# A change to a kernel

A Trainium2 kernel in raw Bass. Each change is traced through the code before it is run; then its result is given, and at the end why.

## The inputs

From the reference program:

~~~python
kernel_name = 'mk_recurrent_d2_jaxref_r8_7eb036'
~~~

The reference program's inputs, by name, type and shape:

~~~text
L0_attn_x: float32 [32, 256, 128]
L0_attn_Wq: float32 [128, 128]
L0_attn_Wk: float32 [128, 128]
L0_attn_Wv: float32 [128, 128]
L0_attn_Wo: float32 [128, 128]
L0_ffn_centroids: float32 [8, 128]
L0_ffn_ln_g: float32 [8, 128]
L0_ffn_ln_b: float32 [8, 128]
L0_ffn_W1: float32 [8, 128, 512]
L0_ffn_b1: float32 [8, 512]
L0_ffn_W2: float32 [8, 512, 128]
L0_ffn_b2: float32 [8, 128]
L1_attn_w_r: float32 [128, 128]
L1_attn_w_k: float32 [128, 128]
L1_attn_w_v: float32 [128, 128]
L1_attn_w_g: float32 [128, 128]
L1_attn_w_o: float32 [128, 128]
L1_attn_time_maa_k: float32 [128]
L1_attn_time_maa_v: float32 [128]
L1_attn_time_maa_r: float32 [128]
L1_attn_time_maa_g: float32 [128]
L1_attn_time_decay: float32 [16]
L1_attn_time_faaaa: float32 [16]
L1_attn_ln_g: float32 [128]
L1_attn_ln_b: float32 [128]
L1_ffn_gate_w: float32 [128, 8]
L1_ffn_gate_b: float32 [8]
L1_ffn_w1: float32 [8, 128, 512]
L1_ffn_b1: float32 [8, 512]
L1_ffn_w2: float32 [8, 512, 128]
L1_ffn_b2: float32 [8, 128]
~~~

## The kernel

This version passes the check below. Parts that the changes do not touch are left out, as marked.

~~~python
from collections import namedtuple
from contextlib import ExitStack
import concourse.bass as bass
from concourse import mybir
ALU = mybir.AluOpType
ACT = mybir.ActivationFunctionType
F32 = mybir.dt.float32
I32 = mybir.dt.int32
U32 = mybir.dt.uint32
AX = mybir.AxisListType
P = 128
B, L, D = 32, 256, 128
TOK = B * L
NT = TOK // P
GT = 4
G = NT // GT
GW = GT * P
E, F = 8, 512
FC = F // P
HEADS, HN = 16, 8
SLOT = 256
HALVES = SLOT // P
CHOICES = (1, 2)
TILES = tuple(TOK * c // SLOT + E - 1 for c in CHOICES)
MAXT = max(TILES)
THR = TOK // SLOT
ROW = D + 2
NO_TOKEN = 2 * TOK
# ... lines 29 to 34 stand in the diff
HUGE = 3.0e38
ENGINES = 5
# ... lines 37 to 40 left out
CREDIT = 2
# ... lines 42 to 44 left out
C_LNB = C_LNG + E
C_CENT = C_LNB + E
# ... lines 47 to 49 left out
class Steps:
    def __init__(self, sem, per=0):
        self.sem, self.per, self.base, self.n = sem, per, 0, 0
    def at(self, i):
        assert self.n in (0, self.per), (self.n, self.per)
        self.base, self.n = i * self.per, 0
    def one(self):
        self.n += 1
        return 1
    def all(self):
        return self.base + self.n
def program(nc, a, out):
    with ExitStack() as ctx:
# ... lines 63 to 66 left out
        X = sb("X", [P, NT, D])
        XN = sb("XN", [P, NT, D])
        S = sb("S", [P, NT, D])
# ... lines 70 to 72 left out
        COLS = sb("COLS", [P, P])
        IDENT = sb("IDENT", [P, P])
# ... lines 75 to 87 left out
        GB = sb("GB", [P, E])
        GWT = sb("GWT", [P, E])
# ... lines 90 to 101 left out
        def carve(space=None, begin=0):
            space = ARENA if space is None else space
            at, words = [begin], space.shape[-1]
# ... lines 105 to 117 left out
        PS = ctx.enter_context(nc.psum_tensor("PS", [P, 8, 512], F32))
        disp = [nc.dram_tensor(f"disp{la}", (FILLS[la] * P * FILL, ROW), F32, kind="Internal").ap() for la in range(2)]
        ybuf = nc.dram_tensor("ybuf", (3 * TOK + P * FILL, D), F32, kind="Internal").ap()
# ... lines 121 to 126 left out
        params_in = sem("params_in")
# ... lines 128 to 140 left out
        x_in = [sem(f"x_in{i}") for i in range(2)]
# ... lines 142 to 145 left out
        LNS = [some(la, "ln_steps var_made sd_made rs_made xn_made xn_kept xn_turned xt_made logits_made lg_kept")
               for la in range(2)]
        w1_made = sem("w1_made")
# ... lines 149 to 153 left out
        got = [sem(f"got{q}") for q in range(YB)]
        FF = [some(la, "turned xf_made h_made "
                       "hid_made y_made dst_steps b2_made par_made y_kept y_out0 y_out1") for la in range(2)]
        CB = [some(la, "u_steps u_made silu_made post_steps x_made") for la in range(2)]
        AT = some("a0", "xs_in0 xs_in1 turned xt_made qkv_made ek_made eq_made v_made phi_steps phi_made "
                        "aug_made masked num_made out_steps out_made o_turned ot_kept s_made s_kept")
        RW = some("a1", "xs_in0 xs_in1 turned xt_made mix_steps mixed kv_proj r_proj g_made k_kept v_kept r_kept "
                        "g_kept kv_made chunk_steps prod_made red_made gn_steps sq_in sq_made "
                        "sd_in sd_made yn_made yt_made ya_made yg_made s_made s_kept pad_zeroed")
        def rounds(eng, first, count, body, ways=2, turns=1):
            with eng.Fori(0, count // (ways * turns)) as it:
                for u in range(ways * turns):
                    q = (first + u) % ways
                    body(it * (ways * turns) + (first + u), q, it * turns + (first + u) // ways)
# ... lines 168 to 173 left out
        def hold(eng, s, value):
            eng.wait_ge(s, value)
            eng.sem_inc(passed, 1)
        def barrier(eng, n):
            eng.drain().then_inc(phase_done, 1)
            eng.wait_ge(phase_done, ENGINES * n)
        def row(arr, g, j):
            return arr[:, bass.ds(g * GT + j, 1), :].rearrange("p a d -> p (a d)")
        def grp(arr, g):
            return arr[:, bass.ds(g * GT, GT), :]
        t1 = carve()
        XN_ST = [t1(GT, D) for _ in range(2)]
# ... lines 186 to 191 stand in the diff
        EXPO = t1(2 * P)
        t2 = carve(S[:].rearrange("p a d -> p (a d)"), NT * D // 2 - 512)
        LG = t2(NT, E)
        RA, RB, RC, RD = [t2(NT, E) for _ in range(4)]
# ... lines 196 to 215 left out
        F_W2 = [t4(FC, D) for _ in range(WB)]
        F_D = [t4(HALVES, ROW) for _ in range(WB)]
        F_C = [t4(HALVES) for _ in range(2)]
        F_X = [t4(SLOT) for _ in range(2)]
        F_H = [t4(FC, SLOT) for _ in range(2)]
# ... lines 221 to 226 stand in the diff
        C_S = [t5(GT, D) for _ in range(2)]
        C_O = [t5(GT, D) for _ in range(2)]
        C_T = [t5(GT, D) for _ in range(2)]
        t6 = carve()
        R_XS = [t6(GT, D) for _ in range(2)]
# ... lines 232 to 250 left out
        def sp_attention_loads(sp, la, dst, sems, turned, src, ahead):
# ... lines 252 to 260 left out
            def both(g, par, use):
                load(g + ahead, (par + ahead) % 2, use)
                stage(g, par, use)
# ... lines 264 to 316 left out
        def pool_store_y(pool, la):
            f = FF[la]
            def store(t, q, use):
                hold(pool, f.y_kept, t + CREDIT + 1)
                for h in range(HALVES):
                    pool.indirect_dma_start(
                        out=ybuf, out_offset=bass.IndirectOffsetOnAxis(ap=DST[:, q, h:h + 1], axis=0),
                        in_=F_Y[q % 2][:, h, :], in_offset=None).then_inc((f.y_out0, f.y_out1)[q % 2], 16)
            tile_rounds(pool, 0, TILES[la], store)
            pool.wait_ge(f.y_out0, 16 * HALVES * ((TILES[la] + 1) // 2))
            pool.wait_ge(f.y_out1, 16 * HALVES * (TILES[la] // 2))
# ... lines 328 to 336 stand in the diff
                hold(pool, CB[1].x_made, g + CREDIT + 1)
                pool.dma_start(out_dram[:, bass.ds(g * GT, GT), :], C_O[par]).then_inc(out_done[par], 16)
            def body(g, q, use):
                second_choice(g, q, use)
                store(g - 2, q % 2)
# ... lines 342 to 344 left out
            rounds(pool, 3, G - YB, body, YB)
            body(G - 1, YB - 1, G // YB - 1)
            for g in (G - 2, G - 1):
# ... lines 348 to 391 stand in the diff
            oh = RA.rearrange("p t e -> p (t e)")
            pe.matmul(PS[:, 4, :], UPPER[:], oh, start=True, stop=True)
            pe.matmul(PS[:, 5, :], ONES[:], oh, start=True, stop=True).then_inc(r.ranks_made, 1)
            pe.wait_ge(ranks_kept, la + 1)
        def pe_linear_attention(pe):
            xs_in = (AT.xs_in0, AT.xs_in1)
            pe.sem_inc(AT.turned, CREDIT)
            pe.sem_inc(AT.s_made, CREDIT)
            def turn(g, par, use):
                pe.wait_ge(xs_in[par], 16 * (use + 1))
                pe.wait_ge(AT.xt_made, g)
                for j in range(GT):
                    last = pe.transpose(PS[:, 0, j * P:(j + 1) * P], A_XS[par][:, j, :], IDENT[:])
                last.then_inc(AT.turned, 1)
            def project(g, par):
                pe.wait_ge(AT.xt_made, g + 1)
# ... lines 408 to 414 left out
            def sums(g, par):
                pe.wait_ge(AT.phi_made, g + 1)
                pe.wait_ge(AT.v_made, g + 1)
                pe.wait_ge(AT.masked, g)
                for s in range(2):
                    for h in range(2):
                        last = pe.matmul(PS[:, 4, s * 256:s * 256 + D + HEADS], A_KF[par][:, 2 * s + h, :],
                                         A_VA[par][:, 2 * s + h, :], start=(h == 0), stop=(h == 1))
                last.then_inc(AT.aug_made, 1)
            def apply(g, par):
                pe.wait_ge(AT.masked, g + 1)
                pe.wait_ge(AT.out_made, g)
                for j in range(GT):
                    last = pe.matmul(A_ND[:, j, 0:D + HEADS], A_QF[par][:, j * P:(j + 1) * P],
                                     A_M[:, j // 2, :], start=True, stop=True)
                last.then_inc(AT.num_made, 1)
# ... lines 431 to 442 left out
            def body(g, par, use, first=False, left=2):
                if left > 0:
                    project(g + 1, 1 - par)
                sums(g, par)
                if not first:
                    turn_back(g - 1)
                if left > 1:
                    turn(g + 2, par, use + 1)
                apply(g, par)
                if not first:
                    final(g - 1)
# ... lines 454 to 464 left out
        def pe_experts(pe, la):
# ... lines 466 to 486 left out
            def result(t, q, use):
                par = q % 2
                pe.wait_ge(f.hid_made, t + CREDIT + 1)
                pe.wait_ge(f.y_kept, t + 1)
                for h in range(HALVES):
                    for c in range(FC):
                        last = pe.matmul(PS[:, 6 + par, h * D:(h + 1) * D], F_H[par][:, c, h * P:(h + 1) * P],
                                         F_W2[q][:, c, :], start=(c == 0), stop=(c == FC - 1))
                last.then_inc(f.y_made, 1)
            def body(t, q, use):
                turn(t + 1, (q + 1) % WB, use + (q + 1) // WB)
                hidden(t, q, use)
                result(t - 1, (q - 1) % WB, use + (q - 1) // WB)
# ... lines 500 to 506 left out
        def pe_recurrence(pe):
# ... lines 508 to 533 left out
            def chunk(g, par, c):
# ... lines 535 to 537 left out
                for h in range(4):
                    kv = KV[par].rearrange("p (h t q) -> p h t q", t=GT, q=64)[:, 4 * c + h, :, :]
                    ps = PS[:, 4 + 2 * (c % 2) + h // 2, (h % 2) * 256:(h % 2 + 1) * 256]
# ... lines 541 to 582 left out
        def all_groups(eng, body):
            body(0, 0, 0, (0, 0, 1, 1))
            body(1, 1, 0, (0, 1, 1, 1))
# ... lines 586 to 593 stand in the diff
                act.wait_ge(s.var_made, i + 1)
                nc.scalar.activation(SM[par][:, 6, cols], SM[par][:, 5, cols], ACT.Sqrt).then_inc(s.sd_made, 1)
            def keep(i, par, use):
                hold(act, s.xn_made, i + 1)
                nc.scalar.activation(grp(XN, use + par * (G // 2)), XN_ST[par], ACT.Copy).then_inc(s.xn_kept, 1)
                act.wait_ge(s.xn_turned, i + CREDIT + 1)
                act.wait_ge(s.logits_made, i + 1)
                nc.scalar.activation(XT_ST[par].rearrange("p a b -> p (a b)"), PS[:, par, :], ACT.Copy
                                     ).then_inc(s.xt_made, 1)
            def second(i, par, use):
                act.wait_ge(nb_made, i - 1)
                for j in range(GT):
                    last = nc.scalar.activation(
# ... lines 607 to 638 stand in the diff
                nc.scalar.activation(A_XT[par].rearrange("p a b -> p (a b)"), PS[:, 0, :], ACT.Copy
                                     ).then_inc(AT.xt_made, 1)
            def exps(g, par):
# ... lines 642 to 644 left out
                nc.scalar.activation(A_VA[par][:, :, 0:D], kv[:, :, 1, :], ACT.Copy).then_inc(AT.v_made, 1)
                nc.scalar.activation(A_E2.rearrange("p a b -> p (a b)"), PS[:, 1, :], ACT.Exp
                                     ).then_inc(AT.eq_made, 1)
            def keep_out(g):
                act.wait_ge(AT.o_turned, g + 1)
                nc.scalar.activation(A_OT, PS[:, 7, :], ACT.Copy).then_inc(AT.ot_kept, 1)
# ... lines 651 to 654 left out
            def body(g, par, use, first=False, left=2):
                if left > 0:
                    exps(g + 1, 1 - par)
                if not first:
                    keep_out(g - 1)
                if left > 1:
                    keep_turned(g + 2, par)
                if not first:
                    keep_s(g - 1)
# ... lines 664 to 673 left out
        def act_experts(act, la, func):
            f = FF[la]
            act.sem_inc(f.hid_made, CREDIT)
            def body(t, q, use):
                par = q % 2
                act.wait_ge(f.h_made, t + CREDIT + 1)
                act.wait_ge(f.par_made, t + 1)
                act.wait_ge(f.y_made, t + 1)
                for c in range(FC):
                    last = nc.scalar.activation(
                        F_H[par][:, c, :], PS[:, 2 + 2 * par + c // 2, (c % 2) * SLOT:(c % 2 + 1) * SLOT],
# ... lines 685 to 692 stand in the diff
                nc.scalar.activation(C_S[par], C_U[par], ACT.Silu).then_inc(b.silu_made, 1)
            rounds(act, 0, G, body)
        def act_recurrence(act):
            def keep_turned(g, par):
                act.wait_ge(RW.turned, g + CREDIT + 1)
                nc.scalar.activation(R_XT[par][:, :, 1:L + 1], PS[:, 0, :].rearrange("p (s t) -> p s t", s=2),
                                     ACT.Copy).then_inc(RW.xt_made, 1)
            def keep_kvr(g, par):
                act.wait_ge(RW.kv_proj, g + 1)
                act.wait_ge(RW.kv_made, g)
                for ps, dst, s in ((1, R_K, RW.k_kept), (2, R_V, RW.v_kept), (3, R_R[par], RW.r_kept)):
                    if ps == 3:
                        act.wait_ge(RW.r_proj, g + 1)
                    nc.scalar.activation(dst.rearrange("p (h t n) -> p t h n", t=GT, n=HN),
                                         PS[:, ps, :].rearrange("p (t h n) -> p t h n", t=GT, n=HN),
                                         ACT.Copy).then_inc(s, 1)
            def gates(g, par, first=False):
# ... lines 710 to 712 left out
                nc.scalar.activation(R_G[par], PS[:, 0, :], ACT.Silu).then_inc(RW.g_kept, 1)
            def squares(g):
                act.wait_ge(RW.sq_in, g + 1)
                nc.scalar.activation(R_SQ, R_YC, ACT.Square).then_inc(RW.sq_made, 1)
# ... lines 717 to 742 left out
            act.sem_inc(RW.s_kept, CREDIT)
# ... lines 744 to 750 left out
            keep_s(G - 2)
            squares(G - 1)
# ... lines 753 to 807 stand in the diff
                    hold(v, s.rs_made, i + 1)
                    hold(v, s.xn_kept, i + 1)
                    hold(v, s.xn_turned, i + 1)
                ins = v.tensor_scalar(XN_ST[par][:, j, :], row(X, use + par * (G // 2), j),
                                      SM[par][:, 0, j:j + 1], SM[par][:, 7, j:j + 1], ALU.subtract, ALU.mult)
                if j == GT - 1:
                    ins.then_inc(s.xn_made, 1)
# ... lines 815 to 822 stand in the diff
                for j in range(GT):
                    if stages[j]:
                        stages[j]()
                    if of_norm and j == 0 and cols.stop == 2 * GT:
                        second_bias(i, par)
                    if of_norm and cols.start == 0:
# ... lines 829 to 862 stand in the diff
            def step(ins):
                ins.then_inc(r.rt_steps, k.one())
                v.wait_ge(r.rt_steps, k.all())
            ie = IE8[:].unsqueeze(1).to_broadcast([P, NT, E])
            wide = lambda ap: ap.unsqueeze(2).to_broadcast([P, NT, E])
            def choose():
# ... lines 869 to 882 left out
                else:
                    v.tensor_tensor(RA, OH[0], OH[1], ALU.add).then_inc(r.onehot_made, 1)
# ... lines 885 to 891 left out
            def keep_ranks():
                v.wait_ge(r.ranks_made, 1)
                v.tensor_copy(RD.rearrange("p t e -> p (t e)"), PS[:, 4, :])
                ins = v.tensor_copy(RB.rearrange("p t e -> p (t e)"), PS[:, 5, :])
# ... lines 896 to 927 left out
        def dve_linear_attention(v):
# ... lines 929 to 931 left out
            choose, _, keep_ranks, running_totals, begins, slots, tiles = dve_route(v, 0)
# ... lines 933 to 963 left out
            def body(g, par, use, final_group=False):
                mask(g)
                if not final_group:
                    phi(g + 1, 1 - par)
                divide(g)
# ... lines 969 to 987 left out
        def dve_experts(v, la):
# ... lines 989 to 992 left out
            def destinations(t, q, use):
# ... lines 994 to 997 left out
                number, first = F_D[q][:, :, D], F_D[q][:, :, D + 1]
# ... lines 999 to 1009 left out
            def inputs(t, q, use):
# ... lines 1011 to 1022 left out
                ps = PS[:, par, 0:SLOT]
# ... lines 1024 to 1035 left out
            def result(t, q, use):
                par = q % 2
                v.wait_ge(f.y_made, t + CREDIT + 1)
# ... lines 1039 to 1042 left out
                ps = PS[:, 6 + par, 0:SLOT].rearrange("p (h d) -> p h d", d=D)
                v.tensor_tensor(F_Y[par], ps, F_B2[par].unsqueeze(1).to_broadcast([P, HALVES, D]), ALU.add
                                ).then_inc(f.y_kept, 1)
            def body(t, q, use):
                e = inputs(t + 1, (q + 1) % WB, use + (q + 1) // WB)
                result(t - 1, (q - 1) % WB, use + (q - 1) // WB)
                out_bias(e, t + 1, (q + 1) % 2)
            for t in range(2):
                out_bias(inputs(t, t, 0), t, t)
# ... lines 1052 to 1081 stand in the diff
                    hold(v, b.x_made, CREDIT + g - 1)
# ... lines 1083 to 1099 stand in the diff
            body(1, 1, 0)
            body(2, 2, 0)
            rounds(v, 3, G - YB, body, YB)
            body(G - 1, YB - 1, G // YB - 1)
            body(G, 0, G // YB, final_group=True)
        def dve_recurrence(v):
# ... lines 1106 to 1110 left out
            v.sem_inc(RW.prod_made, CREDIT)
            def differences(g, par):
                v.wait_ge(RW.xt_made, g + 1)
                v.wait_ge(RW.mixed, g)
                v.tensor_tensor(R_XX.rearrange("p (s t) -> p s t", s=2), R_XT[par][:, :, 0:L],
                                R_XT[par][:, :, 1:L + 1], ALU.subtract).then_inc(RW.mix_steps, 1)
# ... lines 1117 to 1125 left out
            def products(g, par, c):
# ... lines 1127 to 1132 left out
                ps = PS[:, 4 + 2 * (c % 2):6 + 2 * (c % 2), :].rearrange("p b (a n m) -> p (b a) n m", n=HN, m=HN)
# ... lines 1134 to 1136 left out
            def total(g, par, c):
                v.wait_ge(RW.prod_made, 4 * g + c + 1 + CREDIT)
                v.tensor_reduce(R_Y[par][:, c * P:(c + 1) * P].rearrange("p (a m) -> p a m", m=HN),
                                R_P[c % 2].rearrange("p (a n m) -> p a m n", n=HN, m=HN), AX.X, ALU.add
                                ).then_inc(RW.red_made, 1)
# ... lines 1142 to 1157 left out
            def inverses(g):
                v.wait_ge(RW.sd_made, g + 1)
                v.reciprocal(R_SM[:, 3, :], R_SM[:, 2, :]).then_inc(RW.gn_steps, kc.one())
# ... lines 1161 to 1171 left out
            def body(g, par, use, has=(1, 1, 1, 1)):
                before, other = has[1], 1 - par
# ... lines 1174 to 1217 left out
        def _(sp):
            row = lambda n: a[n].rearrange("(o d) -> o d", o=1)
# ... lines 1220 to 1228 left out
            for c, n in ((C_MAA, "time_maa_k"), (C_MAA + 1, "time_maa_v"), (C_MAA + 2, "time_maa_r"),
                         (C_MAA + 3, "time_maa_g"), (C_GNG, "ln_g"), (C_GNB, "ln_b")):
                sp.dma_start(ROWS[c:c + 1, :], row("L1_attn_" + n)).then_inc(cols_in, 16)
            def load_x(i, par, use):
                sp.wait_ge(x_in[par], 16 * use)
                g = use + par * (G // 2)
                sp.dma_start(grp(X, g), x_dram[:, bass.ds(g * GT, GT), :]).then_inc(x_in[par], 16)
            rounds(sp, 2, G - 2, load_x)
            for i, n in enumerate(("w_k", "w_v", "w_r", "w_g", "w_o")):
                sp.dma_start(WNAT[:, i, :], a["L1_attn_" + n]).then_inc(params_in, 16)
            for i, n in enumerate(("Wq", "Wk", "Wv", "Wo")):
                sp.dma_start(WA[:, i, :], a["L0_attn_" + n]).then_inc(params_in, 16)
            sp.dma_start(GWT[:], a["L1_ffn_gate_w"]).then_inc(params_in, 16)
            sp.dma_start(GB[:], row("L1_ffn_gate_b").to_broadcast([P, E])).then_inc(params_in, 16)
            sp.dma_start(TU[:], row("L1_attn_time_faaaa").to_broadcast([P, HEADS])).then_inc(params_in, 16)
# ... lines 1244 to 1250 left out
            barrier(sp, 1)
            sp_attention_loads(sp, 0, A_XS, (AT.xs_in0, AT.xs_in1), AT.turned, XN2, 4)
# ... lines 1253 to 1267 stand in the diff
            def made(ins):
                ins.then_inc(pool_steps, k.one())
                pool.wait_ge(pool_steps, k.all())
# ... lines 1271 to 1307 left out
            barrier(pool, 1)
            pool_send(pool, 0, None)
# ... lines 1310 to 1317 stand in the diff
                    hold(pool, RW.chunk_steps, 4 * g - 4)
                pool.tensor_tensor(
                    KV[par].rearrange("p (a n m) -> p a n m", n=HN, m=HN),
                    R_K.rearrange("p (a n) -> p a n", n=HN).unsqueeze(3).to_broadcast([P, 64, HN, HN]),
# ... lines 1322 to 1330 stand in the diff
            pe.wait_ge(consts_made, 1)
            pe.wait_ge(cols_in, COL_PARAMS)
            pe.transpose(PS[:, 0, 0:P], ROWS, IDENT[:]).then_inc(cols_turned, 1)
            pe.wait_ge(cols_kept, 1)
# ... lines 1335 to 1354 stand in the diff
            nc.scalar.activation(LW[:], TD[:], ACT.Exp).then_inc(lw_made, 1)
            act.wait_ge(consts_made, 1)
            act.wait_ge(lw_made, 2)
            for h in range(HEADS):
# ... lines 1359 to 1404 stand in the diff
        'L1_attn_time_maa_r', 'L1_attn_time_maa_g', 'L1_attn_time_decay', 'L1_attn_time_faaaa', 'L1_attn_ln_g',
        'L1_attn_ln_b', 'L1_ffn_gate_w', 'L1_ffn_gate_b', 'L1_ffn_w1', 'L1_ffn_b1', 'L1_ffn_w2', 'L1_ffn_b2']
def kernel(**inputs):
# ... lines 1408 to 1413 left out
    for name in _INS:
        arr = _np.ascontiguousarray(inputs[name])
# ... lines 1416 to 1421 left out
~~~

## The check

Each version is built for the chip and then run in the instruction-level simulator with its race detector on. The run must end, and the outputs must be finite and agree with the reference within bounds. A version can fail by a data race, a semaphore race, a deadlock, NaN or inf, wrong values, a read of memory that it has not written, or a refusal by the build. The simulator fills memory that was never written with NaN and refuses most reads of bytes that still belong to an earlier tile.

## Change 1, to the kernel above

~~~diff
--- before.py
+++ after.py
@@ -29,6 +29,8 @@
 FILL = 16
 FILLS = tuple(-(-t * SLOT // (P * FILL)) for t in TILES)
 YB = 4
+PT, PAIRS = 2 * GT, G // 2
+GOT_BEFORE = (16 * PAIRS // 2,) * 2 + (0,) * 2
 LN_EPS = 1e-5
 DEN_EPS = 1e-6
 GN_EPS = 1e-5 * 64
@@ -186,6 +188,7 @@
         XT_ST = [t1(GT, P) for _ in range(2)]
         ST = [t1(2 * GT, 6) for _ in range(2)]
         SM = [t1(8, 2 * GT) for _ in range(2)]
+        X_COLS, N_COLS, BOTH_COLS = slice(0, GT), slice(GT, 2 * GT), slice(0, 2 * GT)
         EMPTY = S[:].rearrange("p a d -> p (a d)")[:, 0:FILL * ROW]
         ROWS = t1(P)
         WNAT = t1(5, D)
@@ -221,6 +224,13 @@
         F_Y = [t4(HALVES, D) for _ in range(2)]
         F_PAR = [t4(FC + 2) for _ in range(2)]
         F_B2 = [t4(D) for _ in range(2)]
+        t7 = carve()
+        M_Y = [t7(PT, D) for _ in range(2)]
+        M_W = [t7(PT, D) for _ in range(2)]
+        M_N = [t7(PT, D) for _ in range(2)]
+        M_T = [t7(PT, P) for _ in range(2)]
+        M_ST = [t7(PT, 6) for _ in range(2)]
+        M_SM = [t7(8, PT) for _ in range(2)]
         t5 = carve()
         C_Y = [t5(2 * GT, D) for _ in range(YB)]
         C_U = [t5(GT, D) for _ in range(2)]
@@ -328,9 +338,8 @@
         def weight(i, g):
             return WTS[:, i, bass.ds(g * GT, GT)].unsqueeze(2).to_broadcast([P, GT, D])
         def pool_combine(pool):
-            before = 16 * CHOICES[0] * G // YB
             def second_choice(g, q, use):
-                hold(pool, got[q], before + 16 * CHOICES[1] * (use + 1))
+                hold(pool, got[q], GOT_BEFORE[q] + 16 * CHOICES[1] * (use + 1))
                 y = C_Y[q][:, GT:2 * GT, :]
                 pool.tensor_tensor(y, y, weight(1, g), ALU.mult).then_inc(w1_made, 1)
             def store(g, par):
@@ -348,44 +357,72 @@
                 store(g, g % 2)
             for par in range(2):
                 pool.wait_ge(out_done[par], 16 * G // 2)
-        def sp_fetch_y(sp, la):
+        def sp_fetch_y(sp):
             def fetch(g, q, use, first=False):
                 if not first:
-                    hold(sp, CB[la].u_made, g - YB + 1)
-                for i in range(CHOICES[la]):
+                    hold(sp, CB[1].u_made, g - YB + 1)
+                for i in range(CHOICES[1]):
                     rows = ybuf[i * TOK:(i + 1) * TOK, :].rearrange("(n p) d -> p n d", p=P)
                     sp.dma_start(C_Y[q][:, i * GT:(i + 1) * GT, :], rows[:, bass.ds(g * GT, GT), :]
                                  ).then_inc(got[q], 16)
             for g in range(YB):
                 fetch(g, g, 0, True)
             rounds(sp, YB, G - YB, fetch, YB)
+        def sp_fetch_pairs(sp):
+            rows = ybuf[0:TOK, :].rearrange("(n p) d -> p n d", p=P)
+            def fetch(i, par, use, first=False):
+                if not first:
+                    hold(sp, CB[0].u_made, i - 1)
+                sp.dma_start(M_Y[par], rows[:, bass.ds(i * PT, PT), :]).then_inc(got[par], 16)
+            for i in range(2):
+                fetch(i, i, 0, True)
+            rounds(sp, 2, PAIRS - 2, fetch)
+        def pair(arr, i):
+            return arr[:, bass.ds(i * PT, PT), :]
+        def pool_merge(pool):
+            def add(i, par, use):
+                hold(pool, got[par], 16 * (use + 1))
+                if not (isinstance(i, int) and i < 2):
+                    hold(pool, CB[0].x_made, i - 1)
+                pool.tensor_tensor(M_W[par], M_Y[par], pair(XN, i), ALU.add).then_inc(CB[0].u_made, 1)
+            def result(i, par):
+                hold(pool, CB[0].post_steps, i + 1)
+                pool.tensor_tensor(pair(X, i), pair(X, i), M_W[par], ALU.add).then_inc(CB[0].x_made, 1)
+            def body(i, par, use):
+                add(i, par, use)
+                result(i - 1, 1 - par)
+            add(0, 0, 0)
+            rounds(pool, 1, PAIRS - 2, body)
+            body(PAIRS - 1, 1, PAIRS // 2 - 1)
+            result(PAIRS - 1, 1)
         def pe_norm(pe, la):
             s = LNS[la]
-            router = COLS[:, C_CENT:C_CENT + E] if la == 0 else GWT[:]
+            router = GWT[:] if la else COLS[:, C_CENT:C_CENT + E]
+            norm, turned, n = (M_N, M_T, PT) if la else (XN_ST, XT_ST, GT)
+            steps, banks = NT // n, n // GT
             pe.sem_inc(s.xn_turned, CREDIT)
             pe.sem_inc(s.logits_made, CREDIT)
             def turn(i, par):
                 pe.wait_ge(s.xn_made, i + 1)
                 pe.wait_ge(s.xt_made, i + 1)
-                for j in range(GT):
-                    last = pe.transpose(PS[:, par, j * P:(j + 1) * P], XN_ST[par][:, j, :], IDENT[:])
+                for j in range(n):
+                    last = pe.transpose(PS[:, banks * par + j // GT, j % GT * P:(j % GT + 1) * P],
+                                        norm[par][:, j, :], IDENT[:])
                 last.then_inc(s.xn_turned, 1)
             def logits(i, par):
                 pe.wait_ge(s.xt_made, i + CREDIT + 1)
                 pe.wait_ge(s.lg_kept, i + 1)
-                for j in range(GT):
-                    last = pe.matmul(PS[:, 2 + par, j * E:(j + 1) * E], XT_ST[par][:, j, :], router,
+                for j in range(n):
+                    last = pe.matmul(PS[:, 4 + par, j * E:(j + 1) * E], turned[par][:, j, :], router,
                                      start=True, stop=True)
                 last.then_inc(s.logits_made, 1)
             def body(i, par, use):
                 turn(i, par)
                 logits(i - 1, 1 - par)
             turn(0, 0)
-            body(1, 1, 0)
-            body(2, 0, 1)
-            rounds(pe, 3, G - 4, body, turns=2)
-            body(G - 1, 1, G // 2 - 1)
-            logits(G - 1, 1)
+            rounds(pe, 1, steps - 2, body)
+            body(steps - 1, 1, steps // 2 - 1)
+            logits(steps - 1, 1)
         def pe_ranks(pe, la):
             r = RT[la]
             pe.wait_ge(r.onehot_made, 1)
@@ -586,8 +623,8 @@
             rounds(eng, 2, G - 4, body, turns=2)
             body(G - 2, (G - 2) % 2, (G - 2) // 2, (1, 1, 1, 0))
             body(G - 1, (G - 1) % 2, (G - 1) // 2, (1, 1, 0, 0))
-        def act_norm(act, la):
-            s = LNS[la]
+        def act_norm(act):
+            s = LNS[0]
             act.sem_inc(s.xn_kept, CREDIT)
             act.sem_inc(s.xt_made, CREDIT)
             def root(i, par, cols):
@@ -607,32 +644,54 @@
                         row(XN2, use - 1 + par * (G // 2), j), row(XN, use - 1 + par * (G // 2), j), ACT.Identity,
                         bias=SM[par][:, 4, GT + j:GT + j + 1], scale=SM[par][:, 7, GT + j:GT + j + 1])
                 last.then_inc(xn2_kept, 1)
-            norm_steps(act, la, root, keep, second)
-        def norm_steps(eng, la, first_half, second_half, second_norm):
-            end = G if la else G + 2
-            x_cols, n_cols, all_cols = slice(0, GT), slice(GT, 2 * GT), slice(0, 2 * GT)
-            mid = x_cols if la else all_cols
             def body(i, par, use):
-                first_half(i, par, mid)
-                if la == 0:
-                    second_norm(i - 1, 1 - par, use + par - 1)
-                second_half(i - 1, 1 - par, use + par - 1)
-            first_half(0, 0, x_cols)
-            first_half(1, 1, x_cols)
-            second_half(0, 0, 0)
-            first_half(2, 0, mid)
-            second_half(1, 1, 0)
-            rounds(eng, 3, G - 4, body, turns=2)
+                root(i, par, BOTH_COLS)
+                second(i - 1, 1 - par, use + par - 1)
+                keep(i - 1, 1 - par, use + par - 1)
+            root(0, 0, X_COLS)
+            root(1, 1, X_COLS)
+            keep(0, 0, 0)
+            root(2, 0, BOTH_COLS)
+            keep(1, 1, 0)
+            rounds(act, 3, G - 4, body, turns=2)
             body(G - 1, 1, G // 2 - 1)
-            if la == 0:
-                first_half(G, 0, n_cols)
-            if la == 0:
-                second_norm(G - 1, 1, G // 2 - 1)
-            second_half(G - 1, 1, G // 2 - 1)
-            if la == 0:
-                first_half(G + 1, 1, n_cols)
-                second_norm(G, 0, G // 2)
-                second_norm(G + 1, 1, G // 2)
+            root(G, 0, N_COLS)
+            second(G - 1, 1, G // 2 - 1)
+            keep(G - 1, 1, G // 2 - 1)
+            root(G + 1, 1, N_COLS)
+            second(G, 0, G // 2)
+            second(G + 1, 1, G // 2)
+        def act_merge(act):
+            b, s = CB[0], LNS[1]
+            act.sem_inc(s.xn_kept, CREDIT)
+            act.sem_inc(s.xt_made, CREDIT)
+            def silu(i, par):
+                act.wait_ge(b.u_made, i + 1)
+                nc.scalar.activation(M_W[par], M_W[par], ACT.Silu).then_inc(b.silu_made, 1)
+            def root(i, par):
+                act.wait_ge(s.var_made, i + 1)
+                nc.scalar.activation(M_SM[par][:, 6, :], M_SM[par][:, 5, :], ACT.Sqrt).then_inc(s.sd_made, 1)
+            def keep(i, par):
+                hold(act, s.xn_made, i + 1)
+                nc.scalar.activation(pair(XN, i), M_N[par], ACT.Copy).then_inc(s.xn_kept, 1)
+                act.wait_ge(s.xn_turned, i + CREDIT + 1)
+                act.wait_ge(s.logits_made, i + 1)
+                nc.scalar.activation(M_T[par].rearrange("p (b a) c -> p b (a c)", b=2),
+                                     PS[:, 2 * par:2 * par + 2, :], ACT.Copy).then_inc(s.xt_made, 1)
+            def body(i, par, use):
+                silu(i, par)
+                keep(i - 3, 1 - par)
+                root(i - 1, 1 - par)
+            silu(0, 0)
+            for i in (1, 2):
+                silu(i, i % 2)
+                root(i - 1, (i - 1) % 2)
+            rounds(act, 3, PAIRS - 4, body)
+            body(PAIRS - 1, 1, PAIRS // 2 - 1)
+            keep(PAIRS - 3, 1)
+            root(PAIRS - 1, 1)
+            keep(PAIRS - 2, 0)
+            keep(PAIRS - 1, 1)
         def act_linear_attention(act):
             def keep_turned(g, par):
                 act.wait_ge(AT.turned, g + CREDIT + 1)
@@ -685,8 +744,8 @@
                         func, bias=F_PAR[par][:, c:c + 1])
                 last.then_inc(f.hid_made, 1)
             tile_rounds(act, 0, TILES[la], body)
-        def act_combine(act, la):
-            b = CB[la]
+        def act_combine(act):
+            b = CB[1]
             def body(g, par, use):
                 act.wait_ge(b.u_made, g + 1)
                 act.wait_ge(b.x_made, g + 1)
@@ -753,55 +812,50 @@
             roots(G - 1)
             affine(G - 1)
             keep_s(G - 1)
-        def dve_norm(v, la):
-            s = LNS[la]
+        def variance_stages(v, s, k, st, sm):
+            def sums():
+                v.wait_ge(s.ln_steps, k.all())
+                v.tensor_tensor(sm[:, 0, :], st[:, :, 1], st[:, :, 4], ALU.add).then_inc(s.ln_steps, k.one())
+                v.tensor_tensor(sm[:, 1, :], st[:, :, 1], st[:, :, 4], ALU.subtract)
+                v.tensor_tensor(sm[:, 2, :], st[:, :, 2], st[:, :, 5], ALU.add).then_inc(s.ln_steps, k.one())
+            def squares():
+                v.wait_ge(s.ln_steps, k.all())
+                v.scalar_tensor_tensor(out=sm[:, 3, :], in0=sm[:, 1, :], scalar=D / 4.0, in1=sm[:, 1, :],
+                                       op0=ALU.mult, op1=ALU.mult).then_inc(s.ln_steps, k.one())
+                v.tensor_scalar(sm[:, 0, :], sm[:, 0, :], 0.5, None, ALU.mult).then_inc(s.ln_steps, k.one())
+            def both():
+                v.wait_ge(s.ln_steps, k.all())
+                v.tensor_tensor(sm[:, 4, :], sm[:, 2, :], sm[:, 3, :], ALU.add).then_inc(s.ln_steps, k.one())
+            def variance():
+                v.wait_ge(s.ln_steps, k.all())
+                v.tensor_scalar(sm[:, 5, :], sm[:, 4, :], 1.0 / D, LN_EPS, ALU.mult, ALU.add
+                                ).then_inc(s.var_made, 1)
+            return sums, squares, both, variance
+        def dve_norm(v):
+            s = LNS[0]
             k = Steps(s.ln_steps, 6)
             v.sem_inc(s.lg_kept, CREDIT)
-            def stats(i, par, cols):
+            def moments(i, par, use, cols):
                 k.at(i)
-                has_x, has_n = cols.start == 0, cols.stop == 2 * GT
-                use = (i - par) // 2 if isinstance(i, int) else uses[0]
-                g = use + par * (G // 2)
                 if not (isinstance(i, int) and i < 2):
                     hold(v, s.xn_made, i - 1)
-                if has_x:
-                    if la == 0:
-                        v.wait_ge(x_in[par], 16 * (use + 1))
+                if cols.start == 0:
+                    v.wait_ge(x_in[par], 16 * (use + 1))
                     for j in range(GT):
-                        last = v.bn_stats(ST[par][:, j, :], row(X, g, j))
-                if has_n:
+                        last = v.bn_stats(ST[par][:, j, :], row(X, use + par * (G // 2), j))
+                if cols.stop == 2 * GT:
                     for j in range(GT):
                         last = v.bn_stats(ST[par][:, GT + j, :], XN_ST[par][:, j, :])
                 last.then_inc(s.ln_steps, k.one())
-                if la == 0 and not (isinstance(i, int) and i < 4):
+                if not (isinstance(i, int) and i < 4):
                     hold(v, xn2_kept, i - 3)
-            def chain(i, par, cols):
-                st, sm = ST[par][:, cols, :], SM[par][:, :, cols]
-                def sums():
-                    v.wait_ge(s.ln_steps, k.all())
-                    v.tensor_tensor(sm[:, 0, :], st[:, :, 1], st[:, :, 4], ALU.add).then_inc(s.ln_steps, k.one())
-                    v.tensor_tensor(sm[:, 1, :], st[:, :, 1], st[:, :, 4], ALU.subtract)
-                    v.tensor_tensor(sm[:, 2, :], st[:, :, 2], st[:, :, 5], ALU.add).then_inc(s.ln_steps, k.one())
-                def squares():
-                    v.wait_ge(s.ln_steps, k.all())
-                    v.scalar_tensor_tensor(out=sm[:, 3, :], in0=sm[:, 1, :], scalar=D / 4.0, in1=sm[:, 1, :],
-                                           op0=ALU.mult, op1=ALU.mult).then_inc(s.ln_steps, k.one())
-                    v.tensor_scalar(sm[:, 0, :], sm[:, 0, :], 0.5, None, ALU.mult).then_inc(s.ln_steps, k.one())
-                def both():
-                    v.wait_ge(s.ln_steps, k.all())
-                    v.tensor_tensor(sm[:, 4, :], sm[:, 2, :], sm[:, 3, :], ALU.add).then_inc(s.ln_steps, k.one())
-                def variance():
-                    v.wait_ge(s.ln_steps, k.all())
-                    v.tensor_scalar(sm[:, 5, :], sm[:, 4, :], 1.0 / D, LN_EPS, ALU.mult, ALU.add
-                                    ).then_inc(s.var_made, 1)
-                return sums, squares, both, variance
             def inverses(i, par, cols):
                 v.wait_ge(s.sd_made, i + 1)
                 v.reciprocal(SM[par][:, 7, cols], SM[par][:, 6, cols]).then_inc(s.rs_made, 1)
             def second_bias(i, par):
                 hold(v, s.rs_made, i + 1)
-                v.scalar_tensor_tensor(out=SM[par][:, 4, n_cols], in0=SM[par][:, 0, n_cols], scalar=-1.0,
-                                       in1=SM[par][:, 7, n_cols], op0=ALU.mult, op1=ALU.mult
+                v.scalar_tensor_tensor(out=SM[par][:, 4, N_COLS], in0=SM[par][:, 0, N_COLS], scalar=-1.0,
+                                       in1=SM[par][:, 7, N_COLS], op0=ALU.mult, op1=ALU.mult
                                        ).then_inc(nb_made, 1)
             def apply(i, par, use, j):
                 if j == 0:
@@ -815,8 +869,9 @@
             def step(of_stats=None, of_norm=None):
                 stages = (None,) * GT
                 if of_stats:
-                    stats(of_stats[0], of_stats[1], of_stats[3])
-                    stages = chain(of_stats[0], of_stats[1], of_stats[3])
+                    i, par, use, cols = of_stats
+                    moments(i, par, use, cols)
+                    stages = variance_stages(v, s, k, ST[par][:, cols, :], SM[par][:, :, cols])
                 if of_norm:
                     i, par, use, cols = of_norm
                     inverses(i, par, cols)
@@ -829,34 +884,79 @@
                         apply(i, par, use, j)
             def logits(i, par, use):
                 hold(v, s.logits_made, i + CREDIT + 1)
-                ps = PS[:, 2 + par, 0:GT * E].rearrange("p (t e) -> p t e", e=E)
-                dst = grp(LG, use + par * (G // 2))
-                if la == 0:
-                    v.tensor_copy(dst, ps).then_inc(s.lg_kept, 1)
-                else:
-                    v.tensor_tensor(dst, ps, GB[:].unsqueeze(1).to_broadcast([P, GT, E]), ALU.add
-                                    ).then_inc(s.lg_kept, 1)
-            x_cols, n_cols = slice(0, GT), slice(GT, 2 * GT)
-            mid = x_cols if la else slice(0, 2 * GT)
-            uses = [None]
+                v.tensor_copy(grp(LG, use + par * (G // 2)),
+                              PS[:, 4 + par, 0:GT * E].rearrange("p (t e) -> p t e", e=E)).then_inc(s.lg_kept, 1)
             def body(i, par, use):
-                uses[0] = use
-                step((i, par, use, mid), (i - 1, 1 - par, use + par - 1, mid))
+                step((i, par, use, BOTH_COLS), (i - 1, 1 - par, use + par - 1, BOTH_COLS))
                 logits(i - 3, 1 - par, use + par - 2)
             half = G // 2
-            step((0, 0, 0, x_cols))
-            step((1, 1, 0, x_cols), (0, 0, 0, x_cols))
-            step((2, 0, 1, mid), (1, 1, 0, x_cols))
+            step((0, 0, 0, X_COLS))
+            step((1, 1, 0, X_COLS), (0, 0, 0, X_COLS))
+            step((2, 0, 1, BOTH_COLS), (1, 1, 0, X_COLS))
             rounds(v, 3, G - 4, body, turns=2)
             body(G - 1, 1, half - 1)
-            if la == 0:
-                step((G, 0, half, n_cols), (G - 1, 1, half - 1, mid))
-                step((G + 1, 1, half, n_cols), (G, 0, half, n_cols))
-                step(None, (G + 1, 1, half, n_cols))
-            else:
-                step(None, (G - 1, 1, half - 1, mid))
+            step((G, 0, half, N_COLS), (G - 1, 1, half - 1, BOTH_COLS))
+            step((G + 1, 1, half, N_COLS), (G, 0, half, N_COLS))
+            step(None, (G + 1, 1, half, N_COLS))
             for i in (G - 3, G - 2, G - 1):
                 logits(i, i % 2, i // 2)
+        def dve_merge(v):
+            b, s = CB[0], LNS[1]
+            k = Steps(s.ln_steps, 6)
+            v.sem_inc(s.lg_kept, CREDIT)
+            def gated(i, par):
+                hold(v, b.silu_made, i + 1)
+                v.tensor_tensor(M_W[par], M_W[par], pair(S, i), ALU.mult).then_inc(b.post_steps, 1)
+            def moments(i, par):
+                k.at(i)
+                if not (isinstance(i, int) and i < 2):
+                    hold(v, s.xn_made, i - 1)
+                hold(v, b.x_made, i + 1)
+                for j in range(PT):
+                    last = v.bn_stats(M_ST[par][:, j, :], row(X, 2 * i, j))
+                last.then_inc(s.ln_steps, k.one())
+            def inverses(i, par):
+                v.wait_ge(s.sd_made, i + 1)
+                v.reciprocal(M_SM[par][:, 7, :], M_SM[par][:, 6, :]).then_inc(s.rs_made, 1)
+            def apply(i, par, j):
+                if j == 0:
+                    hold(v, s.rs_made, i + 1)
+                    hold(v, s.xn_kept, i + 1)
+                    hold(v, s.xn_turned, i + 1)
+                ins = v.tensor_scalar(M_N[par][:, j, :], row(X, 2 * i, j), M_SM[par][:, 0, j:j + 1],
+                                      M_SM[par][:, 7, j:j + 1], ALU.subtract, ALU.mult)
+                if j == PT - 1:
+                    ins.then_inc(s.xn_made, 1)
+            def logits(i, par):
+                hold(v, s.logits_made, i + CREDIT + 1)
+                v.tensor_tensor(pair(LG, i), PS[:, 4 + par, 0:PT * E].rearrange("p (t e) -> p t e", e=E),
+                                GB[:].unsqueeze(1).to_broadcast([P, PT, E]), ALU.add).then_inc(s.lg_kept, 1)
+            def body(i, par, use, has=(1, 1, 1, 1)):
+                other = 1 - par
+                stages = (None,) * 4
+                if has[0]:
+                    gated(i, par)
+                if has[1]:
+                    moments(i - 1, other)
+                    stages = variance_stages(v, s, k, M_ST[other], M_SM[other])
+                if has[2]:
+                    inverses(i - 2, par)
+                for j in range(4):
+                    if stages[j]:
+                        stages[j]()
+                    if has[2]:
+                        apply(i - 2, par, 2 * j)
+                        apply(i - 2, par, 2 * j + 1)
+                if has[3]:
+                    logits(i - 3, other)
+            body(0, 0, 0, (1, 0, 0, 0))
+            body(1, 1, 0, (1, 1, 0, 0))
+            body(2, 0, 1, (1, 1, 1, 0))
+            rounds(v, 3, PAIRS - 4, body)
+            body(PAIRS - 1, 1, PAIRS // 2 - 1)
+            body(PAIRS, 0, 0, (0, 1, 1, 1))
+            body(PAIRS + 1, 1, 0, (0, 0, 1, 1))
+            logits(PAIRS - 1, 1)
         def dve_route(v, la):
             c, r = CHOICES[la], RT[la]
             k = Steps(r.rt_steps)
@@ -1052,30 +1152,21 @@
             tile_rounds(v, 1, n - 1, body)
             for t in (n - 2, n - 1):
                 result(t, t % WB, t // WB)
-        def dve_combine(v, la):
-            b, c = CB[la], CHOICES[la]
-            ku = Steps(b.u_steps, 1 if la else 0)
+        def dve_combine(v):
+            b = CB[1]
+            ku = Steps(b.u_steps, 1)
             v.sem_inc(b.x_made, CREDIT)
-            dst = lambda g, par: grp(X, g) if la == 0 else C_O[par]
-            before = 16 * CHOICES[0] * G // YB if la else 0
             def first_choice(g, q, use):
                 ku.at(g)
-                v.wait_ge(got[q], before + 16 * c * (use + 1))
+                v.wait_ge(got[q], GOT_BEFORE[q] + 16 * CHOICES[1] * (use + 1))
                 if not (isinstance(g, int) and g < 2):
                     hold(v, b.silu_made, g - 1)
                 v.tensor_tensor(C_U[q % 2], C_Y[q][:, 0:GT, :], weight(0, g), ALU.mult
                                 ).then_inc(b.u_steps, ku.one())
-            def total(g, q, use):
-                if la == 0:
-                    v.wait_ge(got[q], 16 * c * (use + 1))
-                    if not (isinstance(g, int) and g < 2):
-                        hold(v, b.silu_made, g - 1)
-                    v.tensor_tensor(C_U[q % 2], C_Y[q][:, 0:GT, :], grp(XN, g), ALU.add).then_inc(b.u_made, 1)
-                else:
-                    v.wait_ge(b.u_steps, ku.all())
-                    v.wait_ge(w1_made, g + 1)
-                    v.tensor_tensor(C_U[q % 2], C_U[q % 2], C_Y[q][:, GT:2 * GT, :], ALU.add
-                                    ).then_inc(b.u_made, 1)
+            def total(g, q):
+                v.wait_ge(b.u_steps, ku.all())
+                v.wait_ge(w1_made, g + 1)
+                v.tensor_tensor(C_U[q % 2], C_U[q % 2], C_Y[q][:, GT:2 * GT, :], ALU.add).then_inc(b.u_made, 1)
             def gated(g, par):
                 hold(v, b.silu_made, g + 1)
                 if not (isinstance(g, int) and g < 2):
@@ -1083,17 +1174,17 @@
                 v.tensor_tensor(C_T[par], C_S[par], grp(S, g), ALU.mult).then_inc(b.post_steps, 1)
             def result(g, q, use):
                 par = q % 2
-                if la == 1 and not (isinstance(g, int) and g < 2):
+                if not (isinstance(g, int) and g < 2):
                     v.wait_ge(out_done[par], 16 * (2 * use + q // 2))
                 hold(v, b.post_steps, g + 1)
-                v.tensor_tensor(dst(g, par), C_T[par], grp(X, g), ALU.add).then_inc(b.x_made, 1)
+                v.tensor_tensor(C_O[par], C_T[par], grp(X, g), ALU.add).then_inc(b.x_made, 1)
             def body(g, q, use, first=False, final_group=False):
-                if la and not final_group:
+                if not final_group:
                     first_choice(g, q, use)
                 if not first:
                     gated(g - 1, (q - 1) % 2)
                 if not final_group:
-                    total(g, q, use)
+                    total(g, q)
                 if not first:
                     result(g - 1, (q - 1) % YB, use + (q - 1) // YB)
             body(0, 0, 0, first=True)
@@ -1253,15 +1344,14 @@
             barrier(sp, 2)
             sp_experts(sp, 0)
             barrier(sp, 3)
-            sp_fetch_y(sp, 0)
+            sp_fetch_pairs(sp)
             barrier(sp, 4)
+            sp_attention_loads(sp, 1, R_XS, (RW.xs_in0, RW.xs_in1), RW.turned, XN, 2)
             barrier(sp, 5)
-            sp_attention_loads(sp, 1, R_XS, (RW.xs_in0, RW.xs_in1), RW.turned, XN, 2)
-            barrier(sp, 6)
             load_b2(sp, 1)
             sp_experts(sp, 1)
-            barrier(sp, 7)
-            sp_fetch_y(sp, 1)
+            barrier(sp, 6)
+            sp_fetch_y(sp)
         @block.gpsimd
         def _(pool):
             k = Steps(pool_steps)
@@ -1310,8 +1400,8 @@
             barrier(pool, 2)
             pool_store_y(pool, 0)
             barrier(pool, 3)
+            pool_merge(pool)
             barrier(pool, 4)
-            barrier(pool, 5)
             def kv_products(g, par, first):
                 hold(pool, RW.v_kept, g + 1)
                 if not first:
@@ -1322,9 +1412,9 @@
                     R_V.rearrange("p (a m) -> p a m", m=HN).unsqueeze(2).to_broadcast([P, 64, HN, HN]),
                     ALU.mult).then_inc(RW.kv_made, 1)
             pool_send(pool, 1, kv_products)
+            barrier(pool, 5)
+            pool_store_y(pool, 1)
             barrier(pool, 6)
-            pool_store_y(pool, 1)
-            barrier(pool, 7)
             pool_combine(pool)
         @block.tensor
         def _(pe):
@@ -1335,20 +1425,19 @@
             pe_norm(pe, 0)
             pe.wait_ge(params_in, PARAMS)
             for i in range(5):
-                last = pe.transpose(PS[:, 4 + i // 4, i % 4 * P:(i % 4 + 1) * P], WNAT[:, i, :], IDENT[:])
+                last = pe.transpose(PS[:, 6 + i // 4, i % 4 * P:(i % 4 + 1) * P], WNAT[:, i, :], IDENT[:])
             last.then_inc(wt_turned, 1)
             barrier(pe, 1)
             pe_linear_attention(pe)
             barrier(pe, 2)
             pe_experts(pe, 0)
             barrier(pe, 3)
+            pe_norm(pe, 1)
             barrier(pe, 4)
-            pe_norm(pe, 1)
+            pe_recurrence(pe)
             barrier(pe, 5)
-            pe_recurrence(pe)
+            pe_experts(pe, 1)
             barrier(pe, 6)
-            pe_experts(pe, 1)
-            barrier(pe, 7)
         @block.scalar
         def _(act):
             act.wait_ge(td_in, 16)
@@ -1359,46 +1448,42 @@
                 nc.scalar.activation(TOEP[:, h, :], EXPO, ACT.Exp, scale=LW[:, h:h + 1]).then_inc(exp_made, 1)
             act.wait_ge(cols_turned, 1)
             nc.scalar.activation(COLS[:], PS[:, 0, 0:P], ACT.Copy).then_inc(cols_kept, 1)
-            act_norm(act, 0)
+            act_norm(act)
             act.wait_ge(wt_turned, 1)
             wt = WT[:].rearrange("p a b -> p (a b)")
-            nc.scalar.activation(wt[:, 0:GW], PS[:, 4, :], ACT.Copy)
-            nc.scalar.activation(wt[:, GW:5 * D], PS[:, 5, 0:D], ACT.Copy)
+            nc.scalar.activation(wt[:, 0:GW], PS[:, 6, :], ACT.Copy)
+            nc.scalar.activation(wt[:, GW:5 * D], PS[:, 7, 0:D], ACT.Copy)
             barrier(act, 1)
             act_linear_attention(act)
             barrier(act, 2)
             act_experts(act, 0, ACT.Relu)
             barrier(act, 3)
-            act_combine(act, 0)
+            act_merge(act)
             barrier(act, 4)
-            act_norm(act, 1)
+            act_recurrence(act)
             barrier(act, 5)
-            act_recurrence(act)
+            act_experts(act, 1, ACT.Gelu)
             barrier(act, 6)
-            act_experts(act, 1, ACT.Gelu)
-            barrier(act, 7)
-            act_combine(act, 1)
+            act_combine(act)
         @block.vector
         def _(v):
             v.memset(ROWS, 0.0).then_inc(rows_zeroed, 1)
             v.memset(EMPTY, 0.0).then_inc(rows_zeroed, 1)
             v.wait_ge(lw_made, 1)
             v.tensor_scalar(LW[:], LW[:], 1.0e4, -1.0, ALU.min, ALU.mult).then_inc(lw_made, 1)
-            dve_norm(v, 0)
+            dve_norm(v)
             barrier(v, 1)
             dve_linear_attention(v)
             barrier(v, 2)
             dve_experts(v, 0)
             barrier(v, 3)
-            dve_combine(v, 0)
+            dve_merge(v)
             barrier(v, 4)
-            dve_norm(v, 1)
+            dve_recurrence(v)
             barrier(v, 5)
-            dve_recurrence(v)
+            dve_experts(v, 1)
             barrier(v, 6)
-            dve_experts(v, 1)
-            barrier(v, 7)
-            dve_combine(v, 1)
+            dve_combine(v)
 _INS = ['L0_attn_x', 'L0_attn_Wq', 'L0_attn_Wk', 'L0_attn_Wv', 'L0_attn_Wo', 'L0_ffn_centroids', 'L0_ffn_ln_g',
         'L0_ffn_ln_b', 'L0_ffn_W1', 'L0_ffn_b1', 'L0_ffn_W2', 'L0_ffn_b2', 'L1_attn_w_r', 'L1_attn_w_k',
         'L1_attn_w_v', 'L1_attn_w_g', 'L1_attn_w_o', 'L1_attn_time_maa_k', 'L1_attn_time_maa_v',
~~~

### Trace

1. Hunks in order.
 - Constants: PT=8, PAIRS=8, GOT_BEFORE=(64,64,0,0), and X_COLS/N_COLS/BOTH_COLS.
 - Arena: view t7 holds M_Y, M_W, M_N, M_T, M_ST, M_SM, two of each.
 - Pool: `pool_combine` takes GOT_BEFORE[q]; new `pool_merge` uses got[0..1], XN, X, M_W, CB[0].
 - SP: `sp_fetch_y` serves layer 1 only; new `sp_fetch_pairs`.
 - PE: `pe_norm` takes width n, turn banks `banks*par+j//GT`, logits banks 4+par.
 - ACT: `act_norm` is written out, `act_merge` is new, `act_combine` is layer 1 only.
 - DVE: shared `variance_stages`, `dve_norm` for layer 0, new `dve_merge`, `dve_combine` for layer 1.
 - Main blocks: seven barriers become six; WNAT transposes move to banks 6 and 7.

2. Sizes. TOK=8192, NT=64, G=16, PAIRS=8. GOT_BEFORE[0] is 16*8//2=64. `sp_fetch_pairs` issues pairs 0, 1, then `rounds(sp, 2, 6)` gives 2..7: four per parity, 64 on got[0] and got[1], none on got[2], got[3]. Layer 1 then waits for 64+32*(use+1) or 32*(use+1). The constants agree.

3. Space. t7 needs 4*2048 + 96 + 128 = 8416 words; t5 needs 4096 + 4*1024 = 8192. Growth over t5 is 224 words (896 bytes). t4 and t6 also share the arena, whose total is on left-out lines, so no full sum can be formed.

4. Fetch against add. Can a fetch overwrite M_Y[par] too soon? `hold(sp, CB[0].u_made, i - 1)` at i=2 needs 1, so add(0) has finished; at i=7 it needs 6, so add(5) has finished. The previous DMA on got[par] was fully counted by that add, so two DMAs never share a semaphore in flight. Pool waits for `16 * (use + 1)`: i=0 for 16, i=2 (use 1) for 32, i=7 (use 3) for 64.

5. The M_W chain. Pool add(i), ACT silu in place after u_made i+1, DVE gated in place after silu_made i+1, Pool result after post_steps i+1. Reuse: add(i) holds `CB[0].x_made, i - 1`; at i=2 that is 1, meaning result(0). No credit is put on CB[0].x_made now, since `dve_combine` credits CB[1] only, so the counts are exact. At i=1 inside the loop the hold value is 0 and passes. Pool order is add0; add1, result0; ... add7, result6; result7, and each result needs only gated(i), which DVE issues before waiting for x_made.

6. X and XN. Does keep write XN before Pool reads it? keep(i) waits for xn_made i+1, behind moments(i), which holds x_made i+1, behind add(i). DVE reads `row(X, 2 * i, j)` as tile 8i+j, j to 7, exactly pair i. All of it follows result(i).

7. DVE/ACT schedule, trip i=3. DVE: gated3, moments2 (x_made 3, given by result2 after add3), inverses1 (root1 was issued after silu2), stages with apply1, then logits0. ACT: silu3, keep0 (xn_made 1 from DVE trip 2, turn0), root2. PE: turn0, turn1, logits0, and turn1 needs apply1, which DVE issues before waiting for logits0. Middle trip i=6: apply(4) needs xn_kept 5, that is keeps 0..2, and ACT's trip 5 does keep2. No cycle is closed.

8. Last trips. DVE body(8): moments7, apply6, logits5; body(9): inverses7, apply7, logits6; then logits7. ACT after body(7): keep5, root7, keep6, keep7. keep5 needs apply5 (DVE trip 7) and logits_made 6, that is logits3; PE logits3 needs lg_kept 4, that is DVE logits1. keep7 needs logits5, which needs DVE logits3. Root7 comes after variance7, before inverses7. All parities match i%2.

9. Step counts. moments 1, sums 2, squares 2, both 1 make 6, as `Steps(s.ln_steps, 6)` demands; `k.at(i)` runs before the stages. M_ST and M_SM reuse is covered by xn_made i-1, apply(i-2) of the same parity. M_N reuse waits for xn_kept i+1 and xn_turned i+1 with credits of 2, so the copy and the turn of i-2 are over.

10. PSUM. Layer 1 pair par 0 uses banks 0 and 1, par 1 banks 2 and 3, logits 4 and 5. turn(i) waits for xt_made i+1, so keep(i-2) has read. ACT reads `PS[:, 2 * par:2 * par + 2, :]`, shape [P,2,512], matching `p (b a) c -> p b (a c)`. M_T reuse waits for logits_made i+1, meaning logits(i-2). Logits fill 64 columns. Each has start and stop, so cleared bits damage nothing; the Trainium skill's PSUM page says that first_mm clears bits, not data.

11. LG lives inside S. t2 begins at word 4096-512=3584, so LG is S words 3584..4095, which is the upper half of S pair 3 (3072..4095). The phases formerly kept apart by a barrier now overlap: gated reads S while logits writes LG. Is pair 3 read before the first LG write? DVE body(3) runs `gated(i, par)` for pair 3 first and logits(0) last. Moreover logits(0) waits for logits_made, PE logits0 comes after turn1, and turn1 waits for xn_made 2 from apply1, issued after gated3 on DVE. The Trainium skill's PSUM page calls the VectorE queue strict FIFO. Pairs 4..7 start at 4096, beyond LG, and RA..RD are not written in this phase. The overlap is safe by exactly one place in the body.

12. Layer 0 norm. PE: turn(0), i=1..14, body(15), logits(15), one transpose bank per parity. DVE reads 4+par, matching PE. WNAT transposes go to 6 and 7 and ACT reads 6 and 7 before barrier 1. DVE passes use directly: i=2 gives 1, i=15 gives 7, the old (i-par)//2. ACT order at the end equals the old la=0 branch, root(G), second, keep, root(G+1), second, second.

13. Barriers. All five engines call 1..6 once. Recurrence starts after 4, when M_* users have drained; R_XS loads follow that barrier. Experts 1 start after 5 and the combine after 6. ybuf stores of layer 0 are waited for by Pool before barrier 3.

14. Operands. Pool touches only SBUF; DVE has one PSUM input with GB; the norm order of groups in LG changes only in time, each group keeping its index. `dve_combine` keeps the x_made credit that `act_combine` and the store expect on CB[1].

15. Weighing. No definite fault was found. The riskiest access is the LG write over S pair 3, closed by `gated(i, par)` preceding logits(i-3) in the body and by turn1's wait on xn_made. What remains open is the arena total and left-out lines. The forecast is a pass.

Verdict before the run: it passes the check (chance of passing: 85 in 100).

### Result

The version passed the check.

## Why change 1 passed

A near version failed with a data race:

~~~text
PsumBankConflict: PSUM bank conflict (core 0): PE WRITE(PS) and the earlier DVE READ(PS) both use PSUM bank 4, partitions 0-31, and nothing orders them: the earlier instruction is DVE instruction #370 and engine PE is only synchronized with DVE instructions through #369.
Prior Instruction I-5362 : DVE TensorCopy out=[dt.float32@S_set+3808:[[8192, 128], [1, 32]]] in=[dt.float32@PS_set+2048:[[4096, 128], [1, 32]]]  update:S[lg_kept_0]++1
[cut]
~~~

From that version to this one:

~~~diff
--- before.py
+++ after.py
@@ -1426,5 +1426,5 @@
             pe.wait_ge(params_in, PARAMS)
             for i in range(5):
-                last = pe.transpose(PS[:, 4 + i // 4, i % 4 * P:(i % 4 + 1) * P], WNAT[:, i, :], IDENT[:])
+                last = pe.transpose(PS[:, 6 + i // 4, i % 4 * P:(i % 4 + 1) * P], WNAT[:, i, :], IDENT[:])
             last.then_inc(wt_turned, 1)
             barrier(pe, 1)
@@ -1452,6 +1452,6 @@
             act.wait_ge(wt_turned, 1)
             wt = WT[:].rearrange("p a b -> p (a b)")
-            nc.scalar.activation(wt[:, 0:GW], PS[:, 4, :], ACT.Copy)
-            nc.scalar.activation(wt[:, GW:5 * D], PS[:, 5, 0:D], ACT.Copy)
+            nc.scalar.activation(wt[:, 0:GW], PS[:, 6, :], ACT.Copy)
+            nc.scalar.activation(wt[:, GW:5 * D], PS[:, 7, 0:D], ACT.Copy)
             barrier(act, 1)
             act_linear_attention(act)
~~~

The easiest place to break is the tail of the layer 0 norm. Logits moved from `PS[:, 2 + par, ...]` to `PS[:, 4 + par, ...]` in `pe_norm`, and DVE reads them there. Right after `pe_norm(pe, 0)`, PE transposes WNAT, before `barrier(pe, 1)`. PE's last wait on DVE's reads is in logits(15): `pe.wait_ge(s.lg_kept, i + 1)` needs 16. With the credit of 2, that covers only DVE logits(0) to logits(13).

The near version still wrote the transposes at `4 + i // 4`, banks 4 and 5. Its message names DVE instruction #370 reading `PS_set+2048`, word 2048 = bank 4, and writing `S_set+3808`. LG starts at 3584, so the offset is 224 words, tile 28, group 7: this is logits(14). PE was synchronized only through #369. By the same count, logits(15) in bank 5 was unordered too (not run separately).

Here `PS[:, 6 + i // 4, ...]` and the matching ACT reads use banks 6 and 7, which the layer 0 norm does not touch. In the former kernel, logits in 2 and 3 kept 4 and 5 free.

The rule is in the message and in the Trainium skill's PSUM page: two engines on one bank and quadrant must be ordered, whatever the address.

On a chip. No chip run of this version is shown, and a pass in the simulator leaves that open.

The trace in hindsight. The forecast was right, but on incomplete grounds. Step 12 holds the deciding fact, "WNAT transposes go to 6 and 7", yet it never asks what an unmoved write would meet, and does not count that PE knows DVE reads only through logits(13). Step 15 names the LG write over S pair 3 as the riskiest access; that order is indeed held by `gated(i, par)` and the wait on xn_made, and the pass agrees. The arena total in steps 3 and 15 rested on left-out lines; the pass settles that it builds.

To carry over. When a phase's PSUM banks are renumbered, check the instructions placed after its last loop and before the barrier against the final reads of the new banks, counting the semaphore credit to see which reads PE has not waited for.
